# A change to a kernel

A Trainium2 kernel in Tile. Each change is traced through the code before it is run; then its result is given, and at the end why.

## The inputs

From the reference program:

~~~python
kernel_name = 'mk_seq_postln_d1_jaxref_r4_9e87a6'
_drawn_inputs = setup_inputs
def setup_inputs(seed: int=0):
    np.random.seed(seed)
    _w = jnp.asarray
    def _L0_attn_setup():
        import jax, jax.numpy as jnp
        import numpy as np
        B, T, C = (64, 64, 256)
        N_HEAD, HEAD_SIZE, KV_RANK = (16, 64, 128)
        BLOCK_SIZE = 64
        key = jax.random.key(seed)
        ks = jax.random.split(key, 5)
        HD = N_HEAD * HEAD_SIZE
        def init(k, shape):
            fan_in = shape[0]
            bound = 1.0 / np.sqrt(fan_in)
            return jax.random.uniform(k, shape, jnp.float32, -bound, bound)
        return {'x': jax.random.normal(ks[0], (B, T, C), jnp.float32), 'w_kv_down': init(ks[1], (C, KV_RANK)), 'w_kv_up': init(ks[2], (KV_RANK, 2 * HD)), 'w_q': init(ks[3], (C, HD)), 'w_out': init(ks[4], (HD, C))}
    _L0_attn_in = _L0_attn_setup()
    def _L0_ffn_setup():
        import jax, jax.numpy as jnp
        import numpy as np
        DIM = 256
        NUM_EXPERTS = 8
        HIDDEN = 1024
        CAP_FACTOR = 2.0
        B, S = (4, 512)
        key = jax.random.key(seed)
        ks = jax.random.split(key, 6)
        scale_r = 1.0 / np.sqrt(DIM)
        scale_1 = 1.0 / np.sqrt(DIM)
        scale_2 = 1.0 / np.sqrt(HIDDEN)
        return {'x': jax.random.normal(ks[0], (B, S, DIM), dtype=jnp.float32), 'router_w': jax.random.uniform(ks[1], (NUM_EXPERTS, DIM), jnp.float32, -scale_r, scale_r), 'w1': jax.random.uniform(ks[2], (NUM_EXPERTS, DIM, HIDDEN), jnp.float32, -scale_1, scale_1), 'b1': jax.random.uniform(ks[3], (NUM_EXPERTS, HIDDEN), jnp.float32, -scale_1, scale_1), 'w2': jax.random.uniform(ks[4], (NUM_EXPERTS, HIDDEN, DIM), jnp.float32, -scale_2, scale_2), 'b2': jax.random.uniform(ks[5], (NUM_EXPERTS, DIM), jnp.float32, -scale_2, scale_2)}
    _L0_ffn_in = _L0_ffn_setup()
    _d = {'L0_attn_x': _L0_attn_in['x'], 'L0_attn_w_kv_down': _L0_attn_in['w_kv_down'], 'L0_attn_w_kv_up': _L0_attn_in['w_kv_up'], 'L0_attn_w_q': _L0_attn_in['w_q'], 'L0_attn_w_out': _L0_attn_in['w_out'], 'L0_ffn_router_w': _L0_ffn_in['router_w'], 'L0_ffn_w1': _L0_ffn_in['w1'], 'L0_ffn_b1': _L0_ffn_in['b1'], 'L0_ffn_w2': _L0_ffn_in['w2'], 'L0_ffn_b2': _L0_ffn_in['b2']}
    _x0 = _d['L0_attn_x']
    _d['L0_attn_x'] = jax.random.normal(jax.random.fold_in(jax.random.key(seed), 1), (8, 1024, 256), dtype=_x0.dtype)
    del _x0
    return _d
def setup_inputs(seed=0):
    import zlib
    import numpy as np
    out = dict(_drawn_inputs(seed))
    spreads = {}
    factors = {'L0_attn_w_kv_down': 3.317,
     'L0_attn_w_kv_up': 3.225,
     'L0_attn_w_q': 8.0,
     'L0_attn_w_out': 3.342,
     'L0_ffn_b1': 8.0,
     'L0_ffn_b2': 8.0}
    for name, (base, spread) in spreads.items():
        noise = np.random.default_rng([zlib.crc32(name.encode()), seed]).standard_normal(out[name].shape)
        drawn = base * np.exp(spread * noise) if base else spread * noise
        out[name] = jnp.asarray(drawn.astype(out[name].dtype))
    for name, factor in factors.items():
        out[name] = (out[name] * factor).astype(out[name].dtype)
    return out
~~~

## The kernel

This version passes the check below.

~~~python
import math
import numpy as np
import concourse.bacc as bacc
import concourse.bass as bass
import concourse.tile as tile
from concourse import mybir
from concourse.bass import ts
from concourse.bass_isa import ReduceOp
from concourse.bass_utils import run_bass_kernel_spmd
from concourse.masks import make_identity
from concourse._compat import with_exitstack
F32 = mybir.dt.float32
F32R = mybir.dt.float32r
F16 = mybir.dt.float16
BF16 = mybir.dt.bfloat16
I32 = mybir.dt.int32
AF = mybir.ActivationFunctionType
ALU = mybir.AluOpType
AX = mybir.AxisListType
PSUM = bass.MemoryType.PSUM
DRAM = bass.MemoryType.DRAM
P = 128
EPS = 1e-5
TCKW = {}
EB = 5
EB1 = 3
DLY = 7
HI_DVE = ()
HI_POOL = ()
AB = 4
TOK_AT = 2
BB = 4
P16B = (2, 2)
PTB = (2, 3)
ORDER = (0, 4, 1, 5, 2, 6, 3, 7)
class Split:
    def __init__(self, hi, lo):
        self.hi, self.lo = hi, lo
    def __getitem__(self, key):
        return Split(self.hi[key], self.lo[key])
def mm3(nc, out, w, x, first=True, last=True):
    nc.tensor.matmul(out, lhsT=w.hi, rhs=x.hi, start=first, stop=False)
    nc.tensor.matmul(out, lhsT=w.hi, rhs=x.lo, start=False, stop=False)
    nc.tensor.matmul(out, lhsT=w.lo, rhs=x.hi, start=False, stop=last)
@with_exitstack
def attention_phase(ctx, tc, x, w_down, w_up, w_q, w_out, router_w, x1_d, acc_d, cst):
    nc = tc.nc
    NB, T, C = x.shape
    R = w_down.shape[1]
    HD = w_q.shape[1]
    D = 64
    NPAIR = HD // P
    NQ = T // P
    NCK = C // P
    NG = NQ // 2
    E = router_w.shape[0]
    LN_P = 15 * math.log(2.0)
    wp = ctx.enter_context(tc.tile_pool(name="wp", bufs=1))
    sb = ctx.enter_context(tc.tile_pool(name="sb", bufs=2))
    sm = ctx.enter_context(tc.tile_pool(name="sm", bufs=2))
    ps_s = ctx.enter_context(tc.tile_pool(name="ps_s", bufs=2, space=PSUM))
    ps_y = ctx.enter_context(tc.tile_pool(name="ps_y", bufs=1, space=PSUM))
    ps_m = ctx.enter_context(tc.tile_pool(name="ps_m", bufs=2, space=PSUM))
    ident = cst["ident"]
    mask = wp.tile([P, T], BF16, tag="mask", name="mask")
    nc.gpsimd.memset(mask, 0.0)
    nc.gpsimd.affine_select(
        mask[:, T - P :], mask[:, T - P :], pattern=[[-1, P]], compare_op=ALU.is_ge, fill=1e30, base=0, channel_multiplier=1
    )
    wmax = wp.tile([P, 1], F32, tag="wmax", name="wmax")
    def split_weight(name, src, rows, cols, step):
        hi = wp.tile([P, rows, cols], F32R, tag=name + "h", name=name + "h")
        lo = wp.tile([P, rows, cols], F32R, tag=name + "l", name=name + "l")
        for r in range(rows):
            for c in range(0, cols, step):
                t = sb.tile([P, step], F32, tag="e", name=f"{name}_{r}_{c}", bufs=EB)
                nc.sync.dma_start(t, src[ts(r, P), c : c + step])
                nc.vector.tensor_copy(hi[:, r, c : c + step], t)
                nc.vector.tensor_tensor(lo[:, r, c : c + step], t, hi[:, r, c : c + step].bitcast(F32), ALU.subtract)
        return Split(hi, lo)
    wd = split_weight("wd", w_down, NCK, R, R)
    dram = ctx.enter_context(tc.tile_pool(name="wdram", bufs=1, space=DRAM))
    NGR = NPAIR // 2
    wqk_d = [dram.tile([P, 2, 3, P], F32R, tag=f"wqk{p}", name=f"wqk_d{p}") for p in range(NPAIR)]
    wo_d = [dram.tile([P, 2, C], F32R, tag=f"wo{p}", name=f"wo_d{p}") for p in range(NPAIR)]
    wv_d = [dram.tile([P, 2, 256], F32R, tag=f"wv{g}", name=f"wv_d{g}") for g in range(NGR)]
    wmaxs = wp.tile([P, NGR], F32, tag="wmaxs", name="wmaxs")
    def store_split(dst, srcs, name, mx=None):
        n = sum(w for _, w in srcs)
        t = sb.tile([P, n], F32, tag="e", name="ws" + name, bufs=EB)
        o = 0
        for src, w in srcs:
            nc.sync.dma_start(t[:, o : o + w], src)
            o += w
        hl = sb.tile([P, 2, n], F32R, tag="A", name="wh" + name, bufs=AB)
        nc.scalar.copy(hl[:, 0, :], t)
        nc.vector.tensor_tensor(hl[:, 1, :], t, hl[:, 0, :].bitcast(F32), ALU.subtract)
        if mx is not None:
            nc.vector.tensor_reduce(mx, t, AX.X, ALU.max, apply_absolute_value=True)
        nc.gpsimd.dma_start(dst.rearrange("p s n -> p (s n)").bitcast(F32), hl.rearrange("p s n -> p (s n)").bitcast(F32))
    for p in range(NPAIR):
        srcs = [(w_q[ts(c, P), ts(p, P)], P) for c in range(NCK)] + [(w_up[:, ts(p, P)], P)]
        store_split(wqk_d[p].rearrange("p s k n -> p s (k n)"), srcs, f"qk{p}")
        store_split(wo_d[p], [(w_out[ts(p, P), :], C)], f"o{p}")
        if p % 2 == 0:
            g = p // 2
            store_split(wv_d[g], [(w_up[:, HD + g * 256 : HD + (g + 1) * 256], 256)], f"v{g}", wmaxs[:, g : g + 1])
    def fetch(d, tag, shape, name):
        t = sb.tile(shape, F32R, tag=tag, name=name)
        r = "p s k n -> p (s k n)" if len(shape) == 4 else "p s n -> p (s n)"
        nc.scalar.dma_start(t.rearrange(r).bitcast(F32), d.rearrange(r).bitcast(F32))
        return Split(t[:, 0], t[:, 1])
    def fetch_qk(b, p, st):
        st["wqk", p] = fetch(wqk_d[p], "wqk", [P, 2, 3, P], f"wqk{b}_{p}")
    def fetch_o(b, p, st):
        st["wo", p] = fetch(wo_d[p], "wo", [P, 2, C], f"wo{b}_{p}")
    def fetch_v(b, g, st):
        st["wv", g] = fetch(wv_d[g], "wv", [P, 2, 256], f"wv{b}_{g}")
    rwT = wp.tile([P, NCK, E], F32, tag="rwT", name="rwT")
    rw_sb = sb.tile([E, C], F32, tag="e", name="rw_sb", bufs=EB)
    nc.sync.dma_start(rw_sb, router_w)
    for c in range(NCK):
        pt = ps_m.tile([P, 512], F32, tag="m", name=f"rwt{c}")
        nc.tensor.transpose(pt[:, :E], rw_sb[:, ts(c, P)], ident[:E, :E])
        nc.vector.tensor_copy(rwT[:, c, :], pt[:, :E])
    nc.vector.tensor_reduce(wmax, wmaxs, AX.X, ALU.max)
    wmax_all = wp.tile([P, 1], F32, tag="wmax_all", name="wmax_all")
    nc.gpsimd.partition_all_reduce(wmax_all, wmax, channels=P, reduce_op=ReduceOp.max)
    def load_x(b, st):
        st["xT"] = Split(
            sb.tile([P, NCK, T], F32R, tag="xTh", name=f"xTh{b}", bufs=1),
            sb.tile([P, NCK, T], F32R, tag="xTl", name=f"xTl{b}", bufs=1),
        )
        st["lat"] = Split(
            sb.tile([P, T], F32R, tag="lath", name=f"lath{b}", bufs=1),
            sb.tile([P, T], F32R, tag="latl", name=f"latl{b}", bufs=1),
        )
    def unit_x(b, st, n):
        xt = sb.tile([P, 4, C], F32, tag="e", name=f"xt{b}_{n}", bufs=EB)
        nc.scalar.dma_start(xt, x[b, ts(n, 512), :].rearrange("(t p) c -> p t c", p=P))
        for c in range(NCK):
            pt = ps_m.tile([P, 512], F32, tag="m", name=f"xp{b}_{n}_{c}")
            for j in range(4):
                nc.tensor.transpose(pt[:, ts(j, P)], xt[:, j, ts(c, P)], ident)
            hi = st["xT"].hi[:, c, ts(n, 512)]
            nc.scalar.copy(hi, pt)
            nc.vector.tensor_tensor(st["xT"].lo[:, c, ts(n, 512)], pt, hi.bitcast(F32), ALU.subtract)
    def unit_lat(b, st, n):
        pl = ps_m.tile([P, 512], F32, tag="m", name=f"pl{b}_{n}")
        for c in range(NCK):
            mm3(nc, pl, wd[:, c, :], st["xT"][:, c, ts(n, 512)], c == 0, c == NCK - 1)
        hi = st["lat"].hi[:, ts(n, 512)]
        nc.scalar.copy(hi, pl)
        nc.vector.tensor_tensor(st["lat"].lo[:, ts(n, 512)], pl, hi.bitcast(F32), ALU.subtract)
    def scales(b, st):
        lm = sm.tile([P, 1], F32, tag="lm", name=f"lm{b}")
        nc.vector.tensor_reduce(lm, st["lat"].hi.bitcast(F32), AX.X, ALU.max, apply_absolute_value=True)
        lma = sm.tile([P, 1], F32, tag="lma", name=f"lma{b}")
        nc.gpsimd.partition_all_reduce(lma, lm, channels=P, reduce_op=ReduceOp.max)
        bound = sm.tile([P, 1], F32, tag="bound", name=f"bound{b}")
        nc.vector.tensor_scalar(bound, lma, wmax_all, float(R), ALU.mult, ALU.mult)
        nc.vector.tensor_scalar(bound, bound, 2.0**-90, 2.0**90, ALU.max, ALU.min)
        nc.vector.tensor_single_scalar(bound.bitcast(I32), bound.bitcast(I32), 0x7F800000, ALU.bitwise_and)
        vs = sm.tile([P, 1], F32, tag="vs", name=f"vs{b}")
        nc.vector.tensor_scalar(vs.bitcast(I32), bound.bitcast(I32), -1.0, float((254 + 14) << 23), ALU.mult, ALU.add)
        ys = sm.tile([P, 1], F32, tag="ys", name=f"ys{b}")
        nc.vector.tensor_scalar(ys.bitcast(I32), vs.bitcast(I32), -1.0, float(254 << 23), ALU.mult, ALU.add)
        st["vs"], st["ys"] = vs, ys
    def unit_v(b, g, st, t):
        if t == 0:
            st["v", g] = sb.tile([P, NQ, 4, P], F16, tag="v", name=f"v{b}_{g}")
        v = st["v", g]
        pv = ps_m.tile([P, 2, 256], F32, tag="m", name=f"pv{b}_{g}_{t}")
        for j in range(2):
            mm3(nc, pv[:, j, :], st["lat"][:, ts(t + j, P)], st["wv", g])
        src = pv.rearrange("p b (h d) -> p (b h) d", h=4)
        hi = v[:, t : t + 2, :, 0:D].rearrange("p b h d -> p (b h) d")
        lo = v[:, t : t + 2, :, D:P].rearrange("p b h d -> p (b h) d")
        nc.scalar.activation(hi, src, AF.Copy, scale=st["vs"])
        nc.vector.scalar_tensor_tensor(lo, src, st["vs"], hi, ALU.mult, ALU.subtract)
    def own(h):
        return slice(h * D, h * D + D)
    def other(h):
        return slice(D - h * D, 2 * D - h * D)
    def unit_q(b, p, st, n):
        if n == 0:
            st["A", p] = [sb.tile([P, T], F32R, tag="A", name=f"A{b}_{p}_{h}", bufs=AB) for h in range(2)]
        A = st["A", p]
        s = ts(n, 512)
        pq = ps_m.tile([P, 512], F32, tag="m", name=f"pq{b}_{p}_{n}")
        for c in range(NCK):
            mm3(nc, pq, st["wqk", p][:, c, :], st["xT"][:, c, s], c == 0, c == NCK - 1)
        for h in range(2):
            nc.scalar.activation(A[h][own(h), s], pq[own(h), :], AF.Copy, scale=-0.125)
            nc.vector.scalar_tensor_tensor(
                A[h][other(h), s], pq[own(h), :], -0.125, A[h][own(h), s].bitcast(F32), ALU.mult, ALU.subtract
            )
    def unit_k(b, p, st, n):
        if n == 0:
            st["B", p] = [sb.tile([P, T], F32R, tag="B", name=f"B{b}_{p}_{h}", bufs=BB) for h in range(2)]
            st["kl", p] = sb.tile([P, T], F32R, tag="kl", name=f"kl{b}_{p}")
        B, kl = st["B", p], st["kl", p]
        s = ts(n, 512)
        pk = ps_m.tile([P, 512], F32, tag="m", name=f"pk{b}_{p}_{n}")
        mm3(nc, pk, st["wqk", p][:, 2, :], st["lat"][:, s])
        for h in range(2):
            nc.scalar.copy(B[h][own(h), s], pk[own(h), :])
            nc.vector.tensor_tensor(kl[own(h), s], pk[own(h), :], B[h][own(h), s].bitcast(F32), ALU.subtract)
            nc.scalar.dma_start(B[h][other(h), s].bitcast(F32), B[h][own(h), s].bitcast(F32))
    def probs(tag, i, name, bufs):
        big = i >= NQ // 2
        t = sb.tile([P, 4 * P * (NQ if big else NQ // 2)], F16, tag=f"{tag}{big}", name=f"{tag}{name}_{i}", bufs=bufs[big])
        return t[:, : 4 * P * (i + 1)].rearrange("p (h k s c) -> p h k s c", h=2, s=2, c=P)
    def scores(b, p, h, i, st):
        A, B, kl = st["A", p][h], st["B", p][h], st["kl", p]
        big = i >= NQ // 2
        if h == 0:
            st["p16", i] = probs("p16", i, f"{b}_{p}", P16B)
            if i == ORDER[0]:
                st["rs", p] = sm.tile([P, NQ, 2], F32, tag="rs", name=f"rs{b}_{p}")
        p16 = st["p16", i]
        nk = (i + 1) * P
        u = f"{b}_{p}_{h}_{i}"
        S = ps_s.tile([P, T if big else 512], F32, tag="S2" if big else "S1", name=f"S{u}", bufs=2 if big else 1)
        cs = [slice(c, min(c + 512, nk)) for c in range(0, nk, 512)]
        for c in cs:
            nc.tensor.matmul(S[:, c], lhsT=A[:, ts(i, P)], rhs=B[:, c], start=True, stop=False)
        for c in cs:
            nc.tensor.matmul(S[:, c], lhsT=A[own(h), ts(i, P)], rhs=kl[own(h), c], start=False, stop=True)
        m = sm.tile([P, 2], F32, tag="stat", name=f"stat{u}", bufs=6)
        rs = st["rs", p][:, ORDER.index(i), h : h + 1]
        e = sb.tile([P, T if big else 512], F32, tag="e" if big else "e1", name=f"e{u}", bufs=EB if big else EB1)
        nc.vector.tensor_tensor_reduce(
            out=e[:, :nk], in0=S[:, :nk], in1=mask[:, T - nk :], scale=1.0, scalar=3e38, op0=ALU.add, op1=ALU.min, accum_out=m[:, 0:1]
        )
        nc.vector.tensor_scalar(m[:, 1:2], m[:, 0:1], LN_P, None, ALU.add)
        nc.scalar.activation(e[:, :nk], e[:, :nk], AF.Exp, bias=m[:, 1:2], scale=-1.0, accum_out=rs)
        hi, lo = p16[:, h, :, 0, :], p16[:, h, :, 1, :]
        eb = e[:, :nk].rearrange("p (k c) -> p k c", c=P)
        if (i, h) in HI_POOL:
            nc.gpsimd.tensor_scalar(hi, eb, 1.0, 1.0, ALU.mult, ALU.mult)
        elif (i, h) in HI_DVE:
            nc.vector.tensor_copy(hi, eb)
        else:
            nc.scalar.copy(hi, eb)
        nc.gpsimd.tensor_tensor(lo, eb, hi, ALU.subtract)
        if h == 1:
            pT = probs("pT", i, f"{b}_{p}", PTB)
            st["pT", i] = pT
            nc.sync.dma_start_transpose(pT.rearrange("p h k s q -> p (h k s) q"), p16.rearrange("p h k s c -> p (h k s c)"))
    def values(b, p, i, st):
        v = st["v", p // 2]
        pT = st["pT", i]
        n = ORDER.index(i) % 4
        if n == 0:
            st["py"] = ps_y.tile([P, 512], F32, tag="y", name=f"py{b}_{p}_{i}")
        py = st["py"][:, ts(n, P)]
        for kb in range(i + 1):
            for s, d in ((0, 0), (0, D), (1, 0)):
                for h in range(2):
                    nc.tensor.matmul(
                        py[own(h), :],
                        lhsT=v[:, kb, (p % 2) * 2 + h, d : d + D],
                        rhs=pT[:, h, kb, s, :],
                        start=kb == 0 and (s, d) == (0, 0),
                        stop=kb == i and s == 1,
                    )
    def unit_r(b, p, st, f):
        r = sm.tile([P, NQ], F32, tag="r", name=f"r{b}_{p}_{f}")
        nc.vector.reciprocal(r, st["rs", p][:, ts(f, 4), :].rearrange("p s h -> p (s h)"))
        rb = sb.tile([P, 512], F32, tag="rb", name=f"rb{b}_{p}_{f}", bufs=1)
        rb3 = rb.rearrange("p (n d) -> p n d", d=D)
        nc.gpsimd.tensor_scalar(rb3, r.unsqueeze(2).to_broadcast([P, NQ, D]), 1.0, 1.0, ALU.mult, ALU.mult)
        pr = ps_m.tile([P, 512], F32, tag="m", name=f"pr{b}_{p}_{f}")
        for j in range(4):
            nc.tensor.transpose(pr[:, ts(j, P)], rb[:, ts(j, P)], ident)
        R = sb.tile([P, 512], F32, tag="R", name=f"R{b}_{p}_{f}", bufs=1)
        nc.scalar.copy(R, pr)
        st["R", f] = R
    def unit_y(b, p, st, f):
        y = sb.tile([P, 512], F32, tag="Y", name=f"Y{b}_{p}_{f}", bufs=1)
        nc.vector.tensor_tensor(y, st["py"], st["R", f], ALU.mult)
        s = Split(
            sb.tile([P, 512], F32R, tag="yh", name=f"yh{b}_{p}_{f}"),
            sb.tile([P, 512], F32R, tag="yl", name=f"yl{b}_{p}_{f}"),
        )
        nc.gpsimd.tensor_scalar(s.hi, y, 1.0, 1.0, ALU.mult, ALU.mult)
        nc.gpsimd.tensor_tensor(s.lo, y, s.hi.bitcast(F32), ALU.subtract)
        st["y", f] = s
    def unit_out(b, p, st, f, t):
        if p == 0 and f == 0 and t == 0:
            st["acc"] = sb.tile([P, NQ, C], F32, tag="acc", name=f"acc{b}", bufs=1)
            nc.scalar.dma_start(st["acc"], x[b].rearrange("(t p) c -> p t c", p=P))
        y = st["y", f]
        po = ps_m.tile([P, 2, C], F32, tag="m", name=f"po{b}_{p}_{f}_{t}")
        for j in range(2):
            mm3(nc, po[:, j, :], y[:, ts(t + j, P)], st["wo", p])
        i0, i1 = ORDER[f * 4 + t : f * 4 + t + 2]
        acc = st["acc"][:, i0 : i1 + 1 : i1 - i0, :]
        nc.vector.scalar_tensor_tensor(acc, po, st["ys"], acc, ALU.mult, ALU.add)
    def finish(b, st):
        acc = st["acc"]
        layer_norm(nc, sm, acc, f"a{b}")
        nc.sync.dma_start(x1_d[b][1:, 0:C].rearrange("(t p) c -> p t c", p=P), acc)
        nc.scalar.dma_start(acc_d[b][1:, :].rearrange("(t p) c -> p t c", p=P), acc)
        x1T = [sb.tile([P, T], F32, tag="e", name=f"x1T{b}_{c}", bufs=EB) for c in range(NCK)]
        for c in range(NCK):
            for n in range(T // 512):
                pt = ps_m.tile([P, 512], F32, tag="m", name=f"x1p{b}_{c}_{n}")
                for j in range(4):
                    nc.tensor.transpose(pt[:, ts(j, P)], acc[:, 4 * n + j, ts(c, P)], ident)
                nc.scalar.copy(x1T[c][:, ts(n, 512)], pt)
        pl = ps_m.tile([P, NQ, E], F32, tag="m", name=f"logit{b}")
        for t in range(NQ):
            for c in range(NCK):
                nc.tensor.matmul(pl[:, t, :], lhsT=x1T[c][:, ts(t, P)], rhs=rwT[:, c, :], start=c == 0, stop=c == NCK - 1)
        mx = sm.tile([P, NQ], F32, tag="rmx", name=f"rmx{b}")
        nc.vector.tensor_reduce(mx, pl, AX.X, ALU.max)
        g = sm.tile([P, NQ, E], F32, tag="rg", name=f"rg{b}")
        nc.vector.tensor_tensor(g, pl, mx.unsqueeze(2).to_broadcast([P, NQ, E]), ALU.subtract)
        nc.scalar.activation(g, g, AF.Exp)
        nc.vector.tensor_reduce(mx, g, AX.X, ALU.add)
        nc.vector.reciprocal(mx, mx)
        G = cst["G"][:, :, ts(b, E)]
        nc.vector.tensor_tensor(G, g, mx.unsqueeze(2).to_broadcast([P, NQ, E]), ALU.mult)
        nc.sync.dma_start(x1_d[b][1:, C : C + E].rearrange("(t p) c -> p t c", p=P), G)
    states = [dict() for _ in range(NB)]
    todo = {}
    def at(step, f, *a):
        todo.setdefault(step, []).append((f, a))
    NS = 2 * NQ
    for b in range(NB):
        st = states[b]
        base = (b * NPAIR) * NS
        pre = lambda k: -100 + k if b == 0 else base - NS + k
        at(pre(-1), load_x, b, st)
        for n in range(T // 512):
            at(pre(2 * n), unit_x, b, st, n)
            at(pre(4 + n), unit_lat, b, st, n)
        at(pre(7), scales, b, st)
        for p in range(NPAIR):
            s0 = base + p * NS
            pre = lambda k: -100 + k if s0 == 0 else s0 - NS + k
            at(pre(2), fetch_qk, b, p, st)
            for n in range(T // 512):
                at(pre(11 + n), unit_k, b, p, st, n)
                at(pre(13 + n), unit_q, b, p, st, n)
            if p % 2 == 0:
                at(pre(8), fetch_v, b, p // 2, st)
                for t in range(0, NQ, 2):
                    at(s0 + 1 + t // 2, unit_v, b, p // 2, st, t)
            at(s0 + NS - 6, fetch_o, b, p, st)
            for f in range(2):
                s1 = s0 + f * 8 + 8
                at(s1, unit_r, b, p, st, f)
                at(s1 + DLY, unit_y, b, p, st, f)
                for t in range(0, 4, 2):
                    at(s1 + DLY + 1 + t // 2, unit_out, b, p, st, f, t)
        at(base + NPAIR * NS + DLY + 6, finish, b, st)
    total = NB * NPAIR * NS
    for s in range(min(todo), max(todo) + 1):
        if 0 <= s < total:
            b, r = divmod(s, NPAIR * NS)
            p, r = divmod(r, NS)
            scores(b, p, r % 2, ORDER[r // 2], states[b])
        d = s - DLY
        if 0 <= d < total and d % 2 == 1:
            b, r = divmod(d, NPAIR * NS)
            p, r = divmod(r, NS)
            values(b, p, ORDER[r // 2], states[b])
        for f, a in todo.get(s, []):
            f(*a)
def layer_norm(nc, sm, x, name):
    n = x.shape[1]
    mv = sm.tile([P, n, 2], F32, tag="lnmv", name="lnmv" + name)
    for t in range(n):
        st = sm.tile([P, 6], F32, tag="lnst", name=f"lnst{name}_{t}")
        nc.vector.bn_stats(st, x[:, t, :])
        nc.vector.bn_aggr(mv[:, t, :], st)
    v = sm.tile([P, n], F32, tag="lnv", name="lnv" + name)
    nc.vector.tensor_scalar(v, mv[:, :, 1], EPS, None, ALU.add)
    r = sm.tile([P, n], F32, tag="lnr", name="lnr" + name)
    nc.vector.tensor_single_scalar(r.bitcast(I32), v.bitcast(I32), 1, ALU.logical_shift_right)
    nc.vector.tensor_scalar(r.bitcast(I32), r.bitcast(I32), -1.0, float(0x5F3759DF), ALU.mult, ALU.add)
    t = sm.tile([P, n], F32, tag="lnt", name="lnt" + name)
    for _ in range(4):
        nc.vector.tensor_tensor(t, r, r, ALU.mult)
        nc.vector.tensor_tensor(t, t, v, ALU.mult)
        nc.vector.tensor_scalar(t, t, -0.5, 1.5, ALU.mult, ALU.add)
        nc.vector.tensor_tensor(r, r, t, ALU.mult)
    for k in range(n):
        nc.vector.tensor_scalar(x[:, k, :], x[:, k, :], mv[:, k, 0:1], r[:, k : k + 1], ALU.subtract, ALU.mult)
@with_exitstack
def route_phase(ctx, tc, cst, NB, E, capacity):
    nc = tc.nc
    G, pos, X = cst["G"], cst["pos"], cst["X"]
    NQ = G.shape[1]
    BE = NB * E
    wk = ctx.enter_context(tc.tile_pool(name="wk", bufs=1))
    ps = ctx.enter_context(tc.tile_pool(name="ps_r", bufs=1, space=PSUM))
    ones = wk.tile([P, P], F16, tag="ones", name="ones")
    nc.gpsimd.memset(ones, 1.0)
    tri = wk.tile([P, P], F16, tag="tri", name="tri")
    nc.gpsimd.memset(tri, 1.0)
    nc.gpsimd.affine_select(tri, tri, pattern=[[1, P]], compare_op=ALU.is_gt, fill=0.0, base=0, channel_multiplier=-1)
    row = wk.tile([P, NQ], F32, tag="row", name="row")
    nc.gpsimd.iota(row, pattern=[[P, NQ]], base=1, channel_multiplier=1, allow_small_or_imprecise_dtypes=True)
    def over(a, n):
        return a.unsqueeze(1).to_broadcast([P, NQ, n])
    def count(ge, n, name):
        c = ps.tile([P, n], F32, tag="cnt" + name, name="cnt" + name)
        for t in range(NQ):
            nc.tensor.matmul(c, lhsT=ones, rhs=ge[:, t, :], start=t == 0, stop=t == NQ - 1)
        return c
    HALF = BE // 2
    halves = [slice(k * HALF, (k + 1) * HALF) for k in range(2)]
    thr = wk.tile([P, BE], F32, tag="thr", name="thr")
    nc.vector.memset(thr, 0.0)
    cand = wk.tile([P, BE], F32, tag="cand", name="cand")
    ok = wk.tile([P, BE], I32, tag="ok", name="ok")
    ge = wk.tile([P, NQ, BE], F16, tag="ge", name="ge")
    for bit in range(29, -1, -1):
        for k, s in enumerate(halves):
            nc.vector.tensor_single_scalar(cand[:, s].bitcast(I32), thr[:, s].bitcast(I32), 1 << bit, ALU.bitwise_or)
            nc.vector.tensor_tensor(ge[:, :, s], G[:, :, s], over(cand[:, s], HALF), ALU.is_ge)
            c = count(ge[:, :, s], HALF, str(k))
            nc.vector.tensor_single_scalar(ok[:, s], c, float(capacity), ALU.is_ge)
            nc.vector.copy_predicated(thr[:, s], ok[:, s], cand[:, s])
    def prefix(z, name):
        r = ps.tile([P, NQ, BE], F32, tag="pre", name=name, bufs=2)
        nc.tensor.matmul(r, lhsT=tri, rhs=z[:, 1:, :], start=True, stop=False)
        for j in range(2, NQ):
            nc.tensor.matmul(r[:, j:, :], lhsT=ones, rhs=z[:, 1 : NQ + 1 - j, :], start=False, stop=False)
        nc.tensor.matmul(r, lhsT=ones, rhs=z[:, :NQ, :], start=False, stop=True)
        return r
    gt, eq = ge, wk.tile([P, NQ + 1, BE], F16, tag="eq", name="eq")
    nc.vector.memset(eq[:, 0, :], 0.0)
    nc.vector.tensor_tensor(gt, G, over(thr, BE), ALU.is_gt)
    c = count(gt, BE, "g")
    need = wk.tile([P, BE], F32, tag="need", name="need")
    nc.vector.tensor_scalar(need, c, -1.0, float(capacity), ALU.mult, ALU.add)
    nc.vector.tensor_tensor(eq[:, 1:, :], G, over(thr, BE), ALU.is_equal)
    rank = prefix(eq, "rank")
    few = wk.tile([P, NQ, BE], F16, tag="few", name="few")
    nc.vector.tensor_tensor(few, rank, over(need, BE), ALU.is_lt)
    nc.vector.tensor_tensor(few, few, eq[:, 1:, :], ALU.mult)
    sel = wk.tile([P, NQ + 1, BE], F16, tag="sel", name="sel")
    nc.vector.memset(sel[:, 0, :], 0.0)
    nc.vector.tensor_tensor(sel[:, 1:, :], few, gt, ALU.add)
    slot = prefix(sel, "slot")
    far = float(64 * P)
    q = wk.tile([P, NQ, BE], F32, tag="q", name="q")
    nc.vector.scalar_tensor_tensor(q, sel[:, 1:, :], -far, slot, ALU.mult, ALU.add)
    nc.vector.tensor_scalar(q, q, far, None, ALU.add)
    rowb = row.unsqueeze(2).to_broadcast([P, NQ, BE])
    g1 = wk.tile([P, NQ, BE], F32, tag="g1", name="g1")
    g2 = wk.tile([P, NQ, BE], F32, tag="g2", name="g2")
    nc.vector.tensor_scalar(g1, q, float(P), None, ALU.is_ge)
    nc.vector.tensor_scalar(g2, q, float(2 * P), None, ALU.is_ge)
    nc.vector.scalar_tensor_tensor(q, g1, -float(P), q, ALU.mult, ALU.add)
    nc.vector.scalar_tensor_tensor(pos, g2, -float(P), q, ALU.mult, ALU.add)
    nc.vector.tensor_tensor(X[:, :, :, 2], g2, rowb, ALU.mult)
    nc.vector.tensor_tensor(g2, g1, g2, ALU.subtract)
    nc.vector.tensor_tensor(X[:, :, :, 1], g2, rowb, ALU.mult)
    nc.vector.tensor_scalar(g1, g1, -1.0, 1.0, ALU.mult, ALU.add)
    nc.vector.tensor_tensor(X[:, :, :, 0], g1, rowb, ALU.mult)
@with_exitstack
def expert_phase(ctx, tc, w1, b1, w2, b2, x1_d, acc_d, out, cst, capacity):
    nc = tc.nc
    NB, T, C = out.shape
    E, _, H = w1.shape
    NQ, NCK, NK = T // P, C // P, H // P
    ROW = C + E
    GROUPS = [(o, min(P, capacity + 1 - o)) for o in range(0, capacity + 1, P)]
    N = capacity + 1
    ident = cst["ident"]
    wk = ctx.enter_context(tc.tile_pool(name="fw", bufs=2))
    fs = ctx.enter_context(tc.tile_pool(name="fs", bufs=2))
    sm = ctx.enter_context(tc.tile_pool(name="fsm", bufs=2))
    ps = ctx.enter_context(tc.tile_pool(name="ps_f", bufs=2, space=PSUM))
    iota = wk.tile([P, P], F16, tag="iota", name="iota", bufs=1)
    nc.gpsimd.iota(iota, pattern=[[1, P]], base=0, channel_multiplier=0, allow_small_or_imprecise_dtypes=True)
    def columns(src, n, name):
        rows = src.shape[0] * n
        t = wk.tile([rows, P], F32, tag=name + "r", name=name + "r", bufs=1)
        nc.sync.dma_start(t, src.rearrange("e (k p) -> (e k) p", p=P))
        pt = ps.tile([P, 512], F32, tag="y", name=name + "p", bufs=1)
        nc.tensor.transpose(pt[:, :rows], t, ident[:rows, :rows])
        c = wk.tile([P, rows], F32, tag=name, name=name, bufs=1)
        nc.vector.tensor_copy(c, pt[:, :rows])
        return c
    b1c, b2c = columns(b1, NK, "b1"), columns(b2, NCK, "b2")
    def weights(e):
        w1s = Split(*(wk.tile([P, NCK, H], F32R, tag="w1" + s, name=f"w1{s}{e}") for s in "hl"))
        w2s = Split(*(wk.tile([P, NK, C], F32R, tag="w2" + s, name=f"w2{s}{e}") for s in "hl"))
        steps = []
        def step(w, src, s):
            t = wk.tile([P, 1024], F32, tag="ws", name=f"ws{e}_{len(steps)}")
            hi, lo = w.hi.rearrange("p a b -> p (a b)")[:, s], w.lo.rearrange("p a b -> p (a b)")[:, s]
            nc.sync.dma_start(t if src.shape[0] == P else t.rearrange("p (k c) -> p k c", c=C), src if src.shape[0] == P else src.rearrange("(k p) c -> p k c", p=P))
            nc.scalar.copy(hi, t)
            nc.vector.tensor_tensor(lo, t, hi.bitcast(F32), ALU.subtract)
        for c in range(NCK):
            steps.append((step, (w1s, w1[e, ts(c, P), :], ts(c, H))))
        n = 1024 // C
        for k in range(0, NK, n):
            steps.append((step, (w2s, w2[e, k * P : (k + n) * P, :], slice(k * C, (k + n) * C))))
        return w1s, w2s, steps
    def indices(e, b, st):
        oh = fs.tile([P, NQ, P], F16, tag="oh", name=f"oh{e}_{b}")
        k = b * E + e
        pi = ps.tile([P, len(GROUPS)], F32, tag="i", name=f"pi{e}_{b}", bufs=1)
        for t in range(NQ):
            nc.vector.tensor_scalar(oh[:, t, :], iota, cst["pos"][:, t, k : k + 1], None, ALU.is_equal)
        for t in range(NQ):
            nc.tensor.matmul(pi, lhsT=oh[:, t, :], rhs=cst["X"][:, t, k, :], start=t == 0, stop=t == NQ - 1)
        idx = sm.tile([P, len(GROUPS)], I32, tag="idx", name=f"idx{e}_{b}", bufs=TOK_AT + 6)
        nc.vector.tensor_copy(idx, pi)
        st["idx"] = idx
    def gather(e, b, st):
        tok = fs.tile([P, len(GROUPS), ROW], F32, tag="tok", name=f"tok{e}_{b}", bufs=TOK_AT + 2)
        for g, (o, n) in enumerate(GROUPS):
            nc.gpsimd.indirect_dma_start(
                out=tok[:n, g, :],
                out_offset=None,
                in_=x1_d[b],
                in_offset=bass.IndirectOffsetOnAxis(ap=st["idx"][:n, g : g + 1], axis=0),
            )
        st["tok"] = tok
    def tokens(e, b, st):
        tok = st["tok"]
        tT = Split(*(fs.tile([P, NCK, N], F32R, tag="tT" + s, name=f"tT{s}{e}_{b}") for s in "hl"))
        for c in range(NCK):
            pt = ps.tile([P, N], F32, tag="t", name=f"pt{e}_{b}_{c}", bufs=1)
            for g, (o, n) in enumerate(GROUPS):
                nc.tensor.transpose(pt[:, o : o + n], tok[:n, g, ts(c, P)], ident[:n, :n])
            nc.scalar.copy(tT.hi[:, c, :], pt)
            nc.vector.tensor_tensor(tT.lo[:, c, :], pt, tT.hi[:, c, :].bitcast(F32), ALU.subtract)
        st["tT"] = tT
    def hidden(e, b, st, w1s):
        h = Split(*(fs.tile([P, NK, N], F32R, tag="h" + s, name=f"h{s}{e}_{b}") for s in "hl"))
        for k in range(NK):
            ph = ps.tile([P, N], F32, tag="h", name=f"ph{e}_{b}_{k}", bufs=2)
            for c in range(NCK):
                mm3(nc, ph, w1s[:, c, ts(k, P)], st["tT"][:, c, :], c == 0, c == NCK - 1)
            a = fs.tile([P, N], F32, tag="g", name=f"g{e}_{b}_{k}", bufs=3)
            nc.scalar.activation(a, ph, AF.Gelu, bias=b1c[:, e * NK + k : e * NK + k + 1], scale=1.0)
            nc.vector.tensor_copy(h.hi[:, k, :], a)
            nc.vector.tensor_tensor(h.lo[:, k, :], a, h.hi[:, k, :].bitcast(F32), ALU.subtract)
        st["h"] = h
    def outputs(e, b, st, w2s):
        h, tok, idx = st["h"], st["tok"], st["idx"]
        oT = fs.tile([P, NCK, N], F32, tag="oT", name=f"oT{e}_{b}")
        for c in range(NCK):
            po = ps.tile([P, N], F32, tag="o", name=f"po{e}_{b}_{c}", bufs=2)
            for k in range(NK):
                mm3(nc, po, w2s[:, k, ts(c, P)], h[:, k, :], k == 0, k == NK - 1)
            nc.scalar.activation(oT[:, c, :], po, AF.Identity, bias=b2c[:, e * NCK + c : e * NCK + c + 1], scale=1.0)
        yo = fs.tile([P, len(GROUPS), C], F32, tag="yo", name=f"yo{e}_{b}", bufs=4)
        for g, (o, n) in enumerate(GROUPS):
            py = ps.tile([P, 512], F32, tag="y", name=f"py{e}_{b}_{g}", bufs=1)
            for c in range(NCK):
                nc.tensor.transpose(py[:n, ts(c, P)], oT[:, c, o : o + n], ident)
            nc.vector.tensor_scalar(yo[:n, g, :], py[:n, :C], tok[:n, g, C + e : C + e + 1], None, ALU.mult)
        st["yo"] = yo
    def scatter(e, b, st, g):
        n = GROUPS[g][1]
        nc.gpsimd.indirect_dma_start(
            out=acc_d[b],
            out_offset=bass.IndirectOffsetOnAxis(ap=st["idx"][:n, g : g + 1], axis=0),
            in_=st["yo"][:n, g, :],
            in_offset=None,
            compute_op=ALU.add,
        )
    def finish(b):
        a = fs.tile([P, NQ, C], F32, tag="fin", name=f"fin{b}")
        nc.sync.dma_start(a, acc_d[b][1:, :].rearrange("(t p) c -> p t c", p=P))
        layer_norm(nc, sm, a, f"f{b}")
        nc.sync.dma_start(out[b].rearrange("(t p) c -> p t c", p=P), a)
    units = [(e, b) for e in range(E) for b in range(NB)]
    states = [dict() for _ in units]
    ws = {0: weights(0)}
    for f, a in ws[0][2]:
        f(*a)
    NGR = len(GROUPS)
    for k in range(len(units) + TOK_AT + 2 + NGR):
        if k < len(units):
            indices(*units[k], states[k])
            gather(*units[k], states[k])
        u = k - TOK_AT
        if 0 <= u < len(units):
            tokens(*units[u], states[u])
        u -= 1
        if 0 <= u < len(units):
            e, b = units[u]
            hidden(e, b, states[u], ws[e][0])
            if e + 1 < E:
                if b == 0:
                    ws[e + 1] = weights(e + 1)
                steps = ws[e + 1][2]
                n = len(steps)
                for f, a in steps[b * n // NB : (b + 1) * n // NB]:
                    f(*a)
        u -= 1
        if 0 <= u < len(units):
            e, b = units[u]
            outputs(e, b, states[u], ws[e][1])
        for g in range(NGR - 1, -1, -1):
            if 0 <= u - g < len(units):
                e, b = units[u - g]
                scatter(e, b, states[u - g], g)
                if e == E - 1 and g == NGR - 1:
                    finish(b)
@with_exitstack
def body(ctx, tc, x, w_down, w_up, w_q, w_out, router_w, w1, b1, w2, b2, out):
    nc = tc.nc
    NB, T, C = x.shape
    E = router_w.shape[0]
    capacity = T * 2 // E + 1
    cp = ctx.enter_context(tc.tile_pool(name="cst", bufs=1))
    dram = ctx.enter_context(tc.tile_pool(name="rows", bufs=1, space=DRAM))
    x1_d = [dram.tile([T + 1, C + E], F32, tag=f"x1{b}", name=f"x1_d{b}") for b in range(NB)]
    acc_d = [dram.tile([T + 1, C], F32, tag=f"acc{b}", name=f"acc_d{b}") for b in range(NB)]
    cst = {"ident": cp.tile([P, P], F32, tag="ident", name="ident")}
    make_identity(nc, cst["ident"])
    cst["G"] = cp.tile([P, T // P, NB * E], F32, tag="G", name="G")
    with tc.tile_pool(name="zero", bufs=1) as zp:
        zero = zp.tile([1, C + E], F32, tag="zero", name="zero")
        nc.vector.memset(zero, 0.0)
        for b in range(NB):
            nc.sync.dma_start(x1_d[b][0:1, :], zero)
            nc.scalar.dma_start(acc_d[b][0:1, :], zero[:, :C])
    attention_phase(tc, x, w_down, w_up, w_q, w_out, router_w, x1_d, acc_d, cst)
    with tc.tile_pool(name="slots", bufs=1) as sp:
        cst["pos"] = sp.tile([P, T // P, NB * E], F32, tag="pos", name="pos")
        cst["X"] = sp.tile([P, T // P, NB * E, 3], F16, tag="X", name="X")
        route_phase(tc, cst, NB, E, capacity)
        expert_phase(tc, w1, b1, w2, b2, x1_d, acc_d, out, cst, capacity)
_INS = [
    "L0_attn_x",
    "L0_attn_w_kv_down",
    "L0_attn_w_kv_up",
    "L0_attn_w_q",
    "L0_attn_w_out",
    "L0_ffn_router_w",
    "L0_ffn_w1",
    "L0_ffn_b1",
    "L0_ffn_w2",
    "L0_ffn_b2",
]
def kernel(**inputs):
    nc = bacc.Bacc("TRN2", target_bir_lowering=False, num_devices=1)
    arrays, args = {}, []
    for name in _INS:
        a = np.ascontiguousarray(inputs[name])
        arrays[f"in_{name}_dram"] = a
        args.append(nc.dram_tensor(f"in_{name}_dram", a.shape, mybir.dt.from_np(a.dtype), kind="ExternalInput").ap())
    args.append(nc.dram_tensor("out_0_dram", inputs[_INS[0]].shape, F32, kind="ExternalOutput").ap())
    with tile.TileContext(nc, **TCKW) as tc:
        body(tc, *args)
    r = run_bass_kernel_spmd(nc, [arrays], core_ids=[0])
    return r.results[0]["out_0_dram"]
~~~

## The check

Each version is built for the chip and then run in the instruction-level simulator with its race detector on. The run must end, and the outputs must be finite and agree with the reference within bounds. A version can fail by a data race, a semaphore race, a deadlock, NaN or inf, wrong values, a read of memory that it has not written, or a refusal by the build. The simulator fills memory that was never written with NaN and refuses most reads of bytes that still belong to an earlier tile. Tile gives a tile its slot at its first write; tiles of one tag take their slots in the order in which the code first writes them, while other ready work may be reordered; a deadlock over slots is found when the kernel is built.

## Change 1, to the kernel above

~~~diff
--- before.py
+++ after.py
@@ -28,6 +28,9 @@
 HI_DVE = ()
 HI_POOL = ()
 AB = 4
+FQ = -4
+KAT = (3, 5)
+QAT = (7, 9)
 TOK_AT = 2
 BB = 4
 P16B = (2, 2)
@@ -340,11 +343,11 @@
         at(pre(7), scales, b, st)
         for p in range(NPAIR):
             s0 = base + p * NS
-            pre = lambda k: -100 + k if s0 == 0 else s0 - NS + k
-            at(pre(2), fetch_qk, b, p, st)
+            pre = lambda k: -90 + k if s0 == 0 else s0 - NS + k
+            at(pre(FQ), fetch_qk, b, p, st)
             for n in range(T // 512):
-                at(pre(11 + n), unit_k, b, p, st, n)
-                at(pre(13 + n), unit_q, b, p, st, n)
+                at(pre(KAT[n]), unit_k, b, p, st, n)
+                at(pre(QAT[n]), unit_q, b, p, st, n)
             if p % 2 == 0:
                 at(pre(8), fetch_v, b, p // 2, st)
                 for t in range(0, NQ, 2):
~~~

### Trace

1. The diff, hunk by hunk.
   - Hunk 1 adds `FQ = -4`, `KAT = (3, 5)` and `QAT = (7, 9)`, with no buffer of its own.
   - Hunk 2 changes the inner `pre` for the very first pair from base -100 to -90. It moves `fetch_qk` from `pre(2)` to `pre(-4)` (tag `wqk`), `unit_k` from 11, 12 to 3, 5 (tags `B`, `kl`, PSUM `m`; reads `lat`), and `unit_q` from 13, 14 to 7, 9 (tag `A`, PSUM `m`; reads `xT`). The inner `pre` also places `fetch_v` (tag `wv`).

2. Constants: T=1024, so n is 0 or 1. HD=1024 gives NPAIR=8. NQ=8, NS=16, and `base` = 128b. `KAT` and `QAT` have two entries, so both indices are in range. All shapes and operands stay as they were.

3. First pair, b=0, p=0. `load_x` sits at -101, `unit_x` at -100 and -98, `unit_lat` at -96 and -95, `scales` at -93. `fetch_qk` is now at -94, `unit_k` at -87 and -85, `unit_q` at -83 and -81, `fetch_v` at -82. Weights, `lat` and `xT` are written before their reads. `scores` starts at 0, and `unit_v` at 1 reads `wv` from -82. This pair is in order.

4. Does `wqk` with two buffers rotate too early? For s0=16 the fetch is at -4, `unit_k` at 3 and 5, `unit_q` at 7 and 9. The next fetch is at 12, and the one after at 28. The third tile (28) needs the slot of the tile last read at 32-16-23+0: for pair p that read is s0-7, for pair 1 step 9.

5. Correction to step 4's arithmetic: the slot taken at 28 (pair 3, s0=48) belonged to pair 1, whose last read is `unit_q` at 16-16+9=9. Since 9 is before 28, the rotation closes. `st["wqk", p]` is keyed by pair and per-batch dictionary, so no handle is overwritten.

6. Do `A`, `B` and `kl` still rotate legally? A middle pair s0=64 first writes B and kl at 51 and A at 55. B and A have four slots, two tiles a pair; the displaced pair has s0=32, and its last `scores` is at 47. kl has two slots and displaces the same pair. 47 precedes 51, so no slot waits on a later reader. The transposed copies and PSUM `m` users are emitted complete within each unit.

7. Batch boundary, b=1: base=128, and the outer `pre` is 112+k. `load_x` is at 111, `unit_x` at 112 and 114, `unit_lat` at 116 for n=0 and 117 for n=1, `scales` at 119. For p=0 the inner `pre` is also 112+k: `fetch_qk` at 108, `unit_k` at 115 for n=0 and 117 for n=1, `unit_q` at 119 and 121.

8. Who writes `lat` before `unit_k` at 115? `mm3(nc, pk, st["wqk", p][:, 2, :], st["lat"][:, s])` reads `lath1` and `latl1`, columns 0:512. Their writers are `nc.scalar.copy(hi, pl)` and the subtract into `st["lat"].lo` in `unit_lat`, emitted at 116. `load_x` at 111 only calls `sb.tile`, which writes nothing. The dictionary lookup succeeds, so there is no Python error, but the read is emitted ahead of every write of these tiles. Dependencies follow code order, so the later write becomes a write after that read rather than its source.

9. Could the old contents serve? `lath` has `bufs=1` and `lath0` held the slot; its last readers are `unit_k` of pair 7 (s0=112, steps 99 and 101) and `unit_v` for g=3 (s0=96, up to 100). The new tile has no first write yet, so its bytes are unwritten or belong to `lath0`. The simulator refuses such a read.

10. Remaining reads at the boundary: n=1 at 117 has `unit_lat` appended before `unit_k` in the same list, so it is ordered. `unit_q` at 119 reads `xT` finished at 114. `xT` is first rewritten at 112, after pair 7's `unit_q` at 105. The same fault as step 8 recurs at each later batch, for example b=7: `unit_k` at 883, `unit_lat` at 884.

11. Weighing: the rotations close, and batch 0 is ordered. The read of `lat` one step before its writer is fixed by the emission order and present on every schedule for b≥1. The forecast is a read of unwritten or foreign tile memory. How the builder treats a tile read before its first write is not in the printed lines; a cycle over the missing slot is a less likely form of the same fault.

Verdict before the run: it reads memory that it has not written, or goes out of bounds (chance of passing: 3 in 100).

### Result

The version read memory that it had not written, or went out of bounds.

~~~text
RuntimeError: Attempt to read data for sbuf tensor lath1_4160 (id: 558) accessed memory that's potentially conflicting with
  - lath0_315 (line 138, id: 61)
~~~

## Trying a fix

Steps 8 and 9 found it: `lath1_4160` (id 558) is batch 1's tile, while line 138 and id 61 belong to `lath0_315`. `KAT`'s 3 set it off. With `unit_lat` left unmoved, repair needs `unit_k` no earlier than `pre(4 + n)`; changing `KAT` covers every batch.

~~~diff
--- before.py
+++ after.py
@@ -30,5 +30,5 @@
 AB = 4
 FQ = -4
-KAT = (3, 5)
+KAT = (4, 5)
 QAT = (7, 9)
 TOK_AT = 2
~~~

At b=1, `unit_k` falls at 116 and 117, the steps of `unit_lat`, whose entries are appended first, so `lath` and `latl` are written before being read. The same holds for later batches. `B` and `kl` are first written at s0-12, after the displaced pair's last `scores` at s0-17. No buffer is added. The remaining risk is a semaphore fault, which the refused read may have hidden, in the other early moves. Chance of passing: 88 in 100.

The patched version passed the check.

The run confirms the order of step 116: `unit_lat`, appended first, now feeds `unit_k`. The patched version was not run on a chip. The patch cures the fault and adds no needless order; it gives up one step of `unit_k`'s lead for n=0. In the patched version `FQ = -4`, `QAT` and the -90 base passed together, so that run proves none alone. The order now rests on append order within a shared step. Moving `unit_lat` for n=0 up to `pre(3)` is another possible place to mend; that was not run.

## Why change 1 failed

By the stated check, most reads of a tile while its bytes still belong to an earlier tile are refused, and `unit_k`'s matmul read of `lath1` is one of them. Before the change, `at(pre(11 + n), unit_k, b, p, st, n)` put these reads at 123 and 124, after both `unit_lat` calls.

A chip would be harmed too (not run). By the code's order, half of the keys of batch 1's pair 0 would be formed from other contents, likely batch 0's latents.

The trace in hindsight. The forecast was right. Step 8 decided it, and step 9 named the old owner.

Step 4 is false at "tile last read at 32-16-23+0": that evaluates to -7, while the displaced pair 1 is last read at 16-16+9=9, as step 5 then states. Recounted, the figures 51 against 47 in step 6, 105 before 112 in step 10, and 883 before 884 for b=7 hold.

Step 11 left open how the builder treats a tile read before its first write. The result settles this for the case: the build went through and the simulator refused the read. The patched version passed with the other moves in place, so that refusal hid no second fault that the check finds.

To carry over. When a software-pipelined schedule moves a consumer earlier, compute its step and its producer's step at the first unit of a later batch, not only in a prologue with its own offset. A `sb.tile` call placed before the consumer is not a write.
